# First version of the DLRM tower kernel: embedding gathers, split-precision bilinear pair interaction spread over five engines, and the three-layer top MLP, in raw Bass with hand-written semaphores

A Trainium2 kernel in raw Bass, reviewed for correctness before it was run.

## The reference

~~~python
import numpy as np
import jax
import jax.numpy as jnp
def _softmax(x, axis=-1):
    return jax.nn.softmax(x, axis=axis)
def _gelu(x):
    return jax.nn.gelu(x, approximate=True)
def _silu(x):
    return jax.nn.silu(x)
def _sigmoid(x):
    return jax.nn.sigmoid(x)
def _layernorm(x, axis=-1, eps=1e-05):
    m = jnp.mean(x, axis=axis, keepdims=True)
    v = jnp.var(x, axis=axis, keepdims=True)
    return (x - m) / jnp.sqrt(v + eps)
def _scatter_add(tgt, idx, src, axis=0):
    return tgt.at[idx].add(src)
def _segment_sum(src, seg, n):
    return jax.ops.segment_sum(src, seg, n)
kernel_name = 'mk_dlrm_tower_d1_rec_r8_258692'
def setup_inputs(seed: int=0):
    np.random.seed(seed)
    _w = jnp.asarray
    def _rec_inputs():
        import jax
        import jax.numpy as jnp
        _tk = jax.random.key(seed)
        dense_ctx = jax.random.normal(jax.random.fold_in(_tk, 190), (512, 16), jnp.float32)
        ids = jnp.stack([jax.random.randint(jax.random.fold_in(_tk, 200 + f), (512,), 0, v, jnp.int32) for f, v in enumerate([1000, 1000, 1250, 1250, 12500, 1250, 12500, 125000, 125000, 1250, 1250, 12500, 12500, 1250, 125000, 12500, 1000, 1000, 1000, 12500, 1000, 1250, 1000, 1250, 12500, 12500, 1000, 1250, 1000, 1000, 1000, 1000])], axis=1)
        tbl_0 = 0.05 * jax.random.normal(jax.random.fold_in(_tk, 500 + 0), (1000, 64), jnp.float32)
        tbl_1 = 0.05 * jax.random.normal(jax.random.fold_in(_tk, 500 + 1), (1000, 64), jnp.float32)
        tbl_2 = 0.05 * jax.random.normal(jax.random.fold_in(_tk, 500 + 2), (1250, 64), jnp.float32)
        tbl_3 = 0.05 * jax.random.normal(jax.random.fold_in(_tk, 500 + 3), (1250, 64), jnp.float32)
        tbl_4 = 0.05 * jax.random.normal(jax.random.fold_in(_tk, 500 + 4), (12500, 64), jnp.float32)
        tbl_5 = 0.05 * jax.random.normal(jax.random.fold_in(_tk, 500 + 5), (1250, 64), jnp.float32)
        tbl_6 = 0.05 * jax.random.normal(jax.random.fold_in(_tk, 500 + 6), (12500, 64), jnp.float32)
        tbl_7 = 0.05 * jax.random.normal(jax.random.fold_in(_tk, 500 + 7), (125000, 64), jnp.float32)
        tbl_8 = 0.05 * jax.random.normal(jax.random.fold_in(_tk, 500 + 8), (125000, 64), jnp.float32)
        tbl_9 = 0.05 * jax.random.normal(jax.random.fold_in(_tk, 500 + 9), (1250, 64), jnp.float32)
        tbl_10 = 0.05 * jax.random.normal(jax.random.fold_in(_tk, 500 + 10), (1250, 64), jnp.float32)
        tbl_11 = 0.05 * jax.random.normal(jax.random.fold_in(_tk, 500 + 11), (12500, 64), jnp.float32)
        tbl_12 = 0.05 * jax.random.normal(jax.random.fold_in(_tk, 500 + 12), (12500, 64), jnp.float32)
        tbl_13 = 0.05 * jax.random.normal(jax.random.fold_in(_tk, 500 + 13), (1250, 64), jnp.float32)
        tbl_14 = 0.05 * jax.random.normal(jax.random.fold_in(_tk, 500 + 14), (125000, 64), jnp.float32)
        tbl_15 = 0.05 * jax.random.normal(jax.random.fold_in(_tk, 500 + 15), (12500, 64), jnp.float32)
        tbl_16 = 0.05 * jax.random.normal(jax.random.fold_in(_tk, 500 + 16), (1000, 64), jnp.float32)
        tbl_17 = 0.05 * jax.random.normal(jax.random.fold_in(_tk, 500 + 17), (1000, 64), jnp.float32)
        tbl_18 = 0.05 * jax.random.normal(jax.random.fold_in(_tk, 500 + 18), (1000, 64), jnp.float32)
        tbl_19 = 0.05 * jax.random.normal(jax.random.fold_in(_tk, 500 + 19), (12500, 64), jnp.float32)
        tbl_20 = 0.05 * jax.random.normal(jax.random.fold_in(_tk, 500 + 20), (1000, 64), jnp.float32)
        tbl_21 = 0.05 * jax.random.normal(jax.random.fold_in(_tk, 500 + 21), (1250, 64), jnp.float32)
        tbl_22 = 0.05 * jax.random.normal(jax.random.fold_in(_tk, 500 + 22), (1000, 64), jnp.float32)
        tbl_23 = 0.05 * jax.random.normal(jax.random.fold_in(_tk, 500 + 23), (1250, 64), jnp.float32)
        tbl_24 = 0.05 * jax.random.normal(jax.random.fold_in(_tk, 500 + 24), (12500, 64), jnp.float32)
        tbl_25 = 0.05 * jax.random.normal(jax.random.fold_in(_tk, 500 + 25), (12500, 64), jnp.float32)
        tbl_26 = 0.05 * jax.random.normal(jax.random.fold_in(_tk, 500 + 26), (1000, 64), jnp.float32)
        tbl_27 = 0.05 * jax.random.normal(jax.random.fold_in(_tk, 500 + 27), (1250, 64), jnp.float32)
        tbl_28 = 0.05 * jax.random.normal(jax.random.fold_in(_tk, 500 + 28), (1000, 64), jnp.float32)
        tbl_29 = 0.05 * jax.random.normal(jax.random.fold_in(_tk, 500 + 29), (1000, 64), jnp.float32)
        tbl_30 = 0.05 * jax.random.normal(jax.random.fold_in(_tk, 500 + 30), (1000, 64), jnp.float32)
        tbl_31 = 0.05 * jax.random.normal(jax.random.fold_in(_tk, 500 + 31), (1000, 64), jnp.float32)
        _rk = jax.random.fold_in(_tk, 7)
        W_top1 = 0.0441942 * jax.random.normal(jax.random.fold_in(_tk, 801), (512, 512), jnp.float32)
        W_top2 = 0.0441942 * jax.random.normal(jax.random.fold_in(_tk, 802), (512, 256), jnp.float32)
        W_top3 = 0.0625 * jax.random.normal(jax.random.fold_in(_tk, 803), (256, 1), jnp.float32)
        b_top1 = jnp.zeros((512,), jnp.float32)
        b_top2 = jnp.zeros((256,), jnp.float32)
        return (dense_ctx, ids, tbl_0, tbl_1, tbl_2, tbl_3, tbl_4, tbl_5, tbl_6, tbl_7, tbl_8, tbl_9, tbl_10, tbl_11, tbl_12, tbl_13, tbl_14, tbl_15, tbl_16, tbl_17, tbl_18, tbl_19, tbl_20, tbl_21, tbl_22, tbl_23, tbl_24, tbl_25, tbl_26, tbl_27, tbl_28, tbl_29, tbl_30, tbl_31, W_top1, b_top1, W_top2, b_top2, W_top3)
    dense_ctx, ids, tbl_0, tbl_1, tbl_2, tbl_3, tbl_4, tbl_5, tbl_6, tbl_7, tbl_8, tbl_9, tbl_10, tbl_11, tbl_12, tbl_13, tbl_14, tbl_15, tbl_16, tbl_17, tbl_18, tbl_19, tbl_20, tbl_21, tbl_22, tbl_23, tbl_24, tbl_25, tbl_26, tbl_27, tbl_28, tbl_29, tbl_30, tbl_31, W_top1, b_top1, W_top2, b_top2, W_top3 = _rec_inputs()
    def _L0_rec_setup():
        import jax, jax.numpy as jnp
        import numpy as np
        B = 256
        NUM_FIELDS = 32
        EMBED = 64
        P = NUM_FIELDS * (NUM_FIELDS - 1) // 2
        _ROW, _COL = np.triu_indices(NUM_FIELDS, k=1)
        ROW_IDX = jnp.asarray(_ROW, dtype=jnp.int32)
        COL_IDX = jnp.asarray(_COL, dtype=jnp.int32)
        key = jax.random.key(seed)
        k1, k2 = jax.random.split(key)
        emb_inputs = jax.random.normal(k1, (B, NUM_FIELDS, EMBED), dtype=jnp.float32)
        fan_in = P * EMBED
        fan_out = EMBED
        std = float(np.sqrt(2.0 / (fan_in + fan_out)))
        kernel = jax.random.normal(k2, (EMBED, P, EMBED), dtype=jnp.float32) * std
        return {'emb_inputs': emb_inputs, 'kernel': kernel}
    _L0_rec_all = _L0_rec_setup()
    _L0_rec_in = {k: v for k, v in _L0_rec_all.items() if k in ('kernel',)}
    del _L0_rec_all
    return {'dense_ctx': dense_ctx, 'ids': ids, 'tbl_0': tbl_0, 'tbl_1': tbl_1, 'tbl_2': tbl_2, 'tbl_3': tbl_3, 'tbl_4': tbl_4, 'tbl_5': tbl_5, 'tbl_6': tbl_6, 'tbl_7': tbl_7, 'tbl_8': tbl_8, 'tbl_9': tbl_9, 'tbl_10': tbl_10, 'tbl_11': tbl_11, 'tbl_12': tbl_12, 'tbl_13': tbl_13, 'tbl_14': tbl_14, 'tbl_15': tbl_15, 'tbl_16': tbl_16, 'tbl_17': tbl_17, 'tbl_18': tbl_18, 'tbl_19': tbl_19, 'tbl_20': tbl_20, 'tbl_21': tbl_21, 'tbl_22': tbl_22, 'tbl_23': tbl_23, 'tbl_24': tbl_24, 'tbl_25': tbl_25, 'tbl_26': tbl_26, 'tbl_27': tbl_27, 'tbl_28': tbl_28, 'tbl_29': tbl_29, 'tbl_30': tbl_30, 'tbl_31': tbl_31, 'W_top1': W_top1, 'b_top1': b_top1, 'W_top2': W_top2, 'b_top2': b_top2, 'W_top3': W_top3, 'L0_rec_kernel': _L0_rec_in['kernel']}
def reference(dense_ctx, ids, tbl_0, tbl_1, tbl_2, tbl_3, tbl_4, tbl_5, tbl_6, tbl_7, tbl_8, tbl_9, tbl_10, tbl_11, tbl_12, tbl_13, tbl_14, tbl_15, tbl_16, tbl_17, tbl_18, tbl_19, tbl_20, tbl_21, tbl_22, tbl_23, tbl_24, tbl_25, tbl_26, tbl_27, tbl_28, tbl_29, tbl_30, tbl_31, W_top1, b_top1, W_top2, b_top2, W_top3, L0_rec_kernel):
    import jax
    import jax.numpy as jnp
    def _L0_rec_ref(emb_inputs, kernel):
        import jax, jax.numpy as jnp
        import numpy as np
        B = 256
        NUM_FIELDS = 32
        EMBED = 64
        P = NUM_FIELDS * (NUM_FIELDS - 1) // 2
        _ROW, _COL = np.triu_indices(NUM_FIELDS, k=1)
        ROW_IDX = jnp.asarray(_ROW, dtype=jnp.int32)
        COL_IDX = jnp.asarray(_COL, dtype=jnp.int32)
        p = emb_inputs[:, ROW_IDX]
        q = emb_inputs[:, COL_IDX]
        return jnp.einsum('bne,hne,bnh->bn', p, kernel, q)
    e = jnp.stack([tbl_0[ids[:, 0]], tbl_1[ids[:, 1]], tbl_2[ids[:, 2]], tbl_3[ids[:, 3]], tbl_4[ids[:, 4]], tbl_5[ids[:, 5]], tbl_6[ids[:, 6]], tbl_7[ids[:, 7]], tbl_8[ids[:, 8]], tbl_9[ids[:, 9]], tbl_10[ids[:, 10]], tbl_11[ids[:, 11]], tbl_12[ids[:, 12]], tbl_13[ids[:, 13]], tbl_14[ids[:, 14]], tbl_15[ids[:, 15]], tbl_16[ids[:, 16]], tbl_17[ids[:, 17]], tbl_18[ids[:, 18]], tbl_19[ids[:, 19]], tbl_20[ids[:, 20]], tbl_21[ids[:, 21]], tbl_22[ids[:, 22]], tbl_23[ids[:, 23]], tbl_24[ids[:, 24]], tbl_25[ids[:, 25]], tbl_26[ids[:, 26]], tbl_27[ids[:, 27]], tbl_28[ids[:, 28]], tbl_29[ids[:, 29]], tbl_30[ids[:, 30]], tbl_31[ids[:, 31]]], axis=1)
    z = _L0_rec_ref(e, L0_rec_kernel)
    z = z.reshape(z.shape[0], -1)
    h = jnp.concatenate([z, dense_ctx], axis=1)
    h = jnp.maximum(h @ W_top1 + b_top1, 0.0)
    h = jnp.maximum(h @ W_top2 + b_top2, 0.0)
    y = h @ W_top3
    return y
_drawn_inputs = setup_inputs
def setup_inputs(seed=0):
    import zlib
    import numpy as np
    out = dict(_drawn_inputs(seed))
    spreads = {'b_top1': (0.0, 0.1), 'b_top2': (0.0, 0.1)}
    factors = {'tbl_0': 8.0,
     'tbl_1': 8.0,
     'tbl_2': 8.0,
     'tbl_3': 8.0,
     'tbl_4': 8.0,
     'tbl_5': 8.0,
     'tbl_6': 8.0,
     'tbl_7': 8.0,
     'tbl_8': 8.0,
     'tbl_9': 8.0,
     'tbl_10': 8.0,
     'tbl_11': 8.0,
     'tbl_12': 8.0,
     'tbl_13': 8.0,
     'tbl_14': 8.0,
     'tbl_15': 8.0,
     'tbl_16': 8.0,
     'tbl_17': 8.0,
     'tbl_18': 8.0,
     'tbl_19': 8.0,
     'tbl_20': 8.0,
     'tbl_21': 8.0,
     'tbl_22': 8.0,
     'tbl_23': 8.0,
     'tbl_24': 8.0,
     'tbl_25': 8.0,
     'tbl_26': 8.0,
     'tbl_27': 8.0,
     'tbl_28': 8.0,
     'tbl_29': 8.0,
     'tbl_30': 8.0,
     'tbl_31': 8.0,
     'L0_rec_kernel': 8.0}
    for name, (base, spread) in spreads.items():
        noise = np.random.default_rng([zlib.crc32(name.encode()), seed]).standard_normal(out[name].shape)
        drawn = base * np.exp(spread * noise) if base else spread * noise
        out[name] = jnp.asarray(drawn.astype(out[name].dtype))
    for name, factor in factors.items():
        out[name] = (out[name] * factor).astype(out[name].dtype)
    return out
~~~

## The kernel

A first version; none has passed the check yet.

The kernel computes all 496 bilinear field interactions for 512 samples in four tiles of 128, then runs the top MLP. The interaction weights and the transposed embeddings are each split into a high and a low fp32r part. Stacking the weight halves on the two partition halves lets two fp32r matmuls give nearly fp32 products. Row sums of the products are shared among VectorE, ScalarE and TensorE by a static cost plan, and the tower of one tile is interleaved with the pieces of the next.

~~~python
from contextlib import ExitStack
import concourse.bass as bass
from concourse import mybir
FP32 = mybir.dt.float32
FP32R = mybir.dt.float32r
INT32 = mybir.dt.int32
ALU = mybir.AluOpType
ACT = mybir.ActivationFunctionType
AX_X = mybir.AxisListType.X
P = 128
FIELDS = 32
EMB = 64
NPAIR = FIELDS * (FIELDS - 1) // 2
GROUP = 4
NGROUP = FIELDS // GROUP
KCOLS = NPAIR * EMB
KCHUNK = 16
CW = KCOLS // KCHUNK
HW = CW // 2
BANK = 512
PIECE = 2 * BANK
SLOTS = 3
PRODS = 6
RAWS = 3
PART = 8
def pair_column(i, j):
    return j * (j - 1) // 2 + i
def plan_pieces():
    pieces = [[(1, 0, 1), (2, 0, 2), (3, 0, 3)], [(4, 0, 4), (5, 0, 5)], [(6, 0, 6), (7, 0, 7)]]
    for j in range(8, FIELDS):
        pieces.append([(j, 0, min(j, 16))])
        if j > 16:
            pieces.append([(j, 16, j)])
    return pieces
def plan_reductions(pieces, last_tile):
    load = {"V": 0.0, "A": 0.0, "T": 0.0}
    kinds = []
    for k, piece in enumerate(pieces):
        n = sum(i1 - i0 for _, i0, i1 in piece)
        load["V"] += 0.0667 * n + 0.068 * len(piece) + 0.09
        load["T"] += 0.056 * n + 0.12
        load["A"] += 0.12
        cost = {"V": 0.0667 * n + 0.068, "A": 0.24 * n, "T": 0.11 * n}
        can = ["V", "A"] + (["T"] if n >= 12 else [])
        if last_tile and k >= len(pieces) - 3:
            can = ["V"]
        best = min(can, key=lambda e: load[e] + cost[e])
        load[best] += cost[best]
        if best == "T":
            load["V"] += 0.2
        kinds.append(best)
    return kinds
def dlrm_tower(nc, dense, ids, tables, k_raw, w1, b1, w2, b2, w3, ident_in, y_out):
    TILES = ids.shape[1]
    D1 = w1.shape[2]
    D2 = w2.shape[2]
    A1, A2 = w1.shape[1], w2.shape[1]
    M1, M2 = D1 // P, D2 // P
    NDENSE = dense.shape[2]
    pieces = plan_pieces()
    NP = len(pieces)
    kinds = [plan_reductions(pieces, t == TILES - 1) for t in range(TILES)]
    width = [sum(i1 - i0 for _, i0, i1 in piece) for piece in pieces]
    col0 = [pair_column(piece[0][1], piece[0][0]) for piece in pieces]
    group_of = [piece[0][0] // GROUP for piece in pieces]
    first_piece = [group_of.index(g) for g in range(NGROUP)]
    chunk_of = [-(-(col0[k] + width[k]) * EMB // CW) - 1 for k in range(NP)]
    def count(kind, t, k):
        n = sum(kinds[s].count(kind) for s in range(t))
        return n + kinds[t][:k + 1].count(kind)
    with ExitStack() as ctx:
        def sb(name, shape, dt=FP32):
            return ctx.enter_context(nc.sbuf_tensor(name, shape, dt))
        def psum(name, shape):
            return ctx.enter_context(nc.psum_tensor(name, shape, FP32))
        def sem(name):
            return ctx.enter_context(nc.semaphore(name))
        ksplit = sb("ksplit", [P, KCOLS], FP32R)
        early = sb("early", [P, max(RAWS * HW, A1 * D1 + A2 * D2)])
        kraw = early[:, 0:RAWS * HW].rearrange("p (s n) -> p s n", s=RAWS)
        w1_sb = early[:, 0:A1 * D1].rearrange("p (a m) -> p a m", a=A1)
        w2_sb = early[:, A1 * D1:A1 * D1 + A2 * D2].rearrange("p (a m) -> p a m", a=A2)
        ids_sb = sb("ids_sb", [P, TILES, FIELDS], INT32)
        emb = sb("emb", [P, 2, FIELDS, EMB])
        twice = sb("twice", [P, 2, GROUP, 2, EMB])
        qhi = sb("qhi", [P, 2, GROUP * P], FP32R)
        qlo = sb("qlo", [P, 2, GROUP * P], FP32R)
        prod = sb("prod", [P, PRODS, PIECE])
        z = sb("z", [P, TILES, D1])
        junk = sb("junk", [P, EMB])
        ident = sb("ident", [P, P])
        w3_sb = sb("w3_sb", [P, M2])
        b1_sb = sb("b1_sb", [P, M1])
        b2_sb = sb("b2_sb", [P, M2])
        act_t = sb("act_t", [P, D1])
        h1_t = sb("h1_t", [P, D1])
        h2_t = sb("h2_t", [P, D2])
        y_sb = sb("y_sb", [1, TILES * P])
        ps_t = psum("ps_t", [P, SLOTS, PIECE])
        ps_q = psum("ps_q", [P, GROUP * P])
        ps_m = psum("ps_m", [P, BANK])
        ids_in = sem("ids_in")
        ident_sem = sem("ident_sem")
        weights_in = sem("weights_in")
        dense_in = sem("dense_in")
        raw_in = [sem(f"raw_in{s}") for s in range(RAWS)]
        emb_in = [[sem(f"emb_in{b}_{g}") for g in range(NGROUP)] for b in range(2)]
        khi_done = sem("khi_done")
        klo_done = sem("klo_done")
        twice_done = sem("twice_done")
        turned = sem("turned")
        qhi_done = sem("qhi_done")
        qlo_done = sem("qlo_done")
        pairs_done = sem("pairs_done")
        mult_done = sem("mult_done")
        vsum_done = sem("vsum_done")
        asum_done = sem("asum_done")
        tsum_done = sem("tsum_done")
        tfinal_done = sem("tfinal_done")
        tower_mm = sem("tower_mm")
        tower_act = sem("tower_act")
        y_stored = sem("y_stored")
        TOWER = 4
        TOWER_AT = [6, 9, 12, 15]
        T_LAG = 3
        F_LAG = 4
        def side_steps(t, k):
            steps = []
            if t < TILES and k - T_LAG >= 0 and kinds[t][k - T_LAG] == "T":
                steps.append(("T", t, k - T_LAG))
            if t > 0 and k < T_LAG and kinds[t - 1][NP + k - T_LAG] == "T":
                steps.append(("T", t - 1, NP + k - T_LAG))
            if t > 0 and k in TOWER_AT:
                steps.append(("M", t - 1, TOWER_AT.index(k)))
            return steps
        users = [u for t in range(TILES + 1) for k in range(NP if t < TILES else TOWER_AT[-1] + 1)
                 for u in side_steps(t, k)]
        assert len(set(users)) == len(users)
        def wait_ps_m_free(pe, user):
            n = users.index(user)
            if n == 0:
                return
            kind, t, k = users[n - 1]
            if kind == "T":
                pe.wait_ge(tfinal_done, count("T", t, k))
            else:
                pe.wait_ge(tower_act, t * TOWER + k + 1)
        K_AHEAD = 4
        def chunks_at(k):
            if k < 0:
                return range(0, K_AHEAD)
            return range(K_AHEAD + k, K_AHEAD + k + 1) if K_AHEAD + k < KCHUNK else range(0)
        block = ctx.enter_context(nc.Block())
        @block.sync
        def _(sp):
            sp.dma_start(ids_sb[:], ids).then_inc(ids_in, 16)
            for c in range(KCHUNK):
                if c >= RAWS:
                    sp.wait_ge(klo_done, c - RAWS + 1)
                sp.dma_start(kraw[:, c % RAWS, :], k_raw[c]).then_inc(raw_in[c % RAWS], 16)
                if c == 0:
                    sp.dma_start(ident[:], ident_in).then_inc(ident_sem, 16)
            sp.dma_start(z[:, :, NPAIR:NPAIR + NDENSE], dense).then_inc(dense_in, 16)
            sp.wait_ge(klo_done, KCHUNK)
            sp.dma_start(w1_sb, w1).then_inc(weights_in, 16)
            sp.dma_start(w2_sb, w2).then_inc(weights_in, 16)
            sp.dma_start(w3_sb[:], w3).then_inc(weights_in, 16)
            sp.dma_start(b1_sb[:], b1).then_inc(weights_in, 16)
            sp.dma_start(b2_sb[:], b2).then_inc(weights_in, 16)
            sp.wait_ge(tower_act, TILES * TOWER)
            sp.dma_start(y_out, y_sb[:]).then_inc(y_stored, 16)
            sp.wait_ge(y_stored, 16)
        @block.gpsimd
        def _(pool):
            pool.wait_ge(ids_in, 16)
            for t in range(TILES):
                if t >= 2:
                    pool.wait_ge(mult_done, (t - 1) * NP)
                for f in range(FIELDS):
                    pool.indirect_dma_start(
                        emb[:, t % 2, f, :], None, tables[f],
                        bass.IndirectOffsetOnAxis(ap=ids_sb[:, t, f:f + 1], axis=0),
                    ).then_inc(emb_in[t % 2][f // GROUP], 16)
        def wait_emb(eng, t, g):
            eng.wait_ge(emb_in[t % 2][g], 16 * GROUP * (t // 2 + 1))
        @block.scalar
        def _(act):
            def split_chunk(c):
                act.wait_ge(raw_in[c % RAWS], 16 * (c // RAWS + 1))
                for half in range(2):
                    o = c * CW + half * HW
                    rows = slice(half * 64, half * 64 + 64)
                    last = act.activation(ksplit[rows, o:o + HW], kraw[rows, c % RAWS, :], ACT.Copy)
                last.then_inc(khi_done, 1)
            def double_rows(n):
                t, g = divmod(n, NGROUP)
                wait_emb(act, t, g)
                if n >= 2:
                    act.wait_ge(turned, n - 1)
                src = emb[:, t % 2, GROUP * g:GROUP * (g + 1), :]
                act.activation(twice[:, n % 2], src.unsqueeze(2).broadcast_to([P, GROUP, 2, EMB]),
                               ACT.Copy).then_inc(twice_done, 1)
            def high_q(n):
                t, g = divmod(n, NGROUP)
                act.wait_ge(turned, n + 1)
                if n >= 2:
                    s, h = divmod(n - 2, NGROUP)
                    act.wait_ge(pairs_done, s * NP + (first_piece[h + 1] if h + 1 < NGROUP else NP))
                act.activation(qhi[:, n % 2], ps_q[:], ACT.Copy).then_inc(qhi_done, 1)
            def tower(t, step):
                act.wait_ge(tower_mm, t * TOWER + step + 1)
                if step == 0:
                    last = act.activation(act_t[:], ps_m[:], ACT.Copy)
                elif step == 1:
                    act.wait_ge(weights_in, 80)
                    for m in range(M1):
                        last = act.activation(h1_t[:, m * P:(m + 1) * P], ps_m[:, m * P:(m + 1) * P],
                                              ACT.Relu, bias=b1_sb[:, m:m + 1])
                elif step == 2:
                    for m in range(M2):
                        last = act.activation(h2_t[:, m * P:(m + 1) * P], ps_m[:, m * P:(m + 1) * P],
                                              ACT.Relu, bias=b2_sb[:, m:m + 1])
                else:
                    last = act.activation(y_sb[:, t * P:(t + 1) * P], ps_m[0:1, 0:P], ACT.Copy)
                last.then_inc(tower_act, 1)
            def sum_piece(t, k):
                act.wait_ge(mult_done, t * NP + k + 1)
                for c in range(width[k]):
                    src = prod[:, (t * NP + k) % PRODS, c * EMB:(c + 1) * EMB]
                    last = act.activation(junk[:], src, ACT.Copy, accum_out=z[:, t, col0[k] + c:col0[k] + c + 1])
                last.then_inc(asum_done, 1)
            for c in chunks_at(-1):
                split_chunk(c)
            double_rows(0)
            high_q(0)
            for t in range(TILES):
                for k in range(NP):
                    g = group_of[k]
                    n = t * NGROUP + g + 1
                    if t > 0 and k in TOWER_AT:
                        tower(t - 1, TOWER_AT.index(k))
                    if k == first_piece[g] and n < TILES * NGROUP:
                        double_rows(n)
                    if k == first_piece[g] and n < TILES * NGROUP:
                        high_q(n)
                    if t == 0:
                        for c in chunks_at(k):
                            split_chunk(c)
                    if kinds[t][k] == "A":
                        sum_piece(t, k)
            for step in range(TOWER):
                tower(TILES - 1, step)
        @block.vector
        def _(dve):
            def split_chunk(c):
                dve.wait_ge(khi_done, c + 1)
                for half in range(2):
                    o = c * CW + half * HW
                    rows = slice(half * 64, half * 64 + 64)
                    other = slice(64 - half * 64, 128 - half * 64)
                    last = dve.tensor_tensor(ksplit[other, o:o + HW], kraw[rows, c % RAWS, :],
                                             ksplit[rows, o:o + HW], ALU.subtract)
                last.then_inc(klo_done, 1)
            def low_q(n):
                dve.wait_ge(qhi_done, n + 1)
                dve.tensor_tensor(qlo[:, n % 2], ps_q[:], qhi[:, n % 2], ALU.subtract).then_inc(qlo_done, 1)
            def multiply(t, k):
                n = t * NP + k
                if n >= PRODS:
                    s, h = divmod(n - PRODS, NP)
                    done = {"V": vsum_done, "A": asum_done, "T": tsum_done}[kinds[s][h]]
                    dve.wait_ge(done, count(kinds[s][h], s, h))
                dve.wait_ge(pairs_done, n + 1)
                o = 0
                for j, i0, i1 in pieces[k]:
                    w = (i1 - i0) * EMB
                    last = dve.tensor_tensor(
                        prod[:, n % PRODS, o:o + w], ps_t[:, n % SLOTS, o:o + w],
                        emb[:, t % 2, i0:i1, :].rearrange("p i e -> p (i e)"), ALU.mult)
                    o += w
                last.then_inc(mult_done, 1)
            def sum_piece(t, k):
                dve.wait_ge(mult_done, t * NP + k + 1)
                src = prod[:, (t * NP + k) % PRODS, 0:width[k] * EMB].rearrange("p (n e) -> p n e", e=EMB)
                dve.tensor_reduce(z[:, t, col0[k]:col0[k] + width[k]], src, AX_X, ALU.add).then_inc(vsum_done, 1)
            def finish_sum(t, k):
                dve.wait_ge(tsum_done, count("T", t, k))
                src = ps_m[:, 0:width[k] * PART].rearrange("p (n r) -> p n r", r=PART)
                dve.tensor_reduce(z[:, t, col0[k]:col0[k] + width[k]], src, AX_X, ALU.add).then_inc(tfinal_done, 1)
            for c in chunks_at(-1):
                split_chunk(c)
            low_q(0)
            for t in range(TILES):
                for k in range(NP):
                    multiply(t, k)
                    if t == 0:
                        for c in chunks_at(k):
                            split_chunk(c)
                    for lag, kind, do in ((1, "V", sum_piece), (F_LAG, "T", finish_sum)):
                        s, h = divmod(t * NP + k - lag, NP)
                        if s >= 0 and kinds[s][h] == kind:
                            do(s, h)
                    g = group_of[k]
                    n = t * NGROUP + g + 1
                    if k == first_piece[g] and n < TILES * NGROUP:
                        low_q(n)
            t = TILES - 1
            for lag, kind, do in ((F_LAG, "T", finish_sum), (1, "V", sum_piece)):
                for h in range(NP - lag, NP):
                    if kinds[t][h] == kind:
                        do(t, h)
        @block.tensor
        def _(pe):
            def turn(n):
                pe.wait_ge(twice_done, n + 1)
                if n >= 1:
                    pe.wait_ge(qlo_done, n)
                for f in range(GROUP):
                    last = pe.transpose(ps_q[:, f * P:(f + 1) * P],
                                        twice[:, n % 2, f].rearrange("p a e -> p (a e)"), ident[:])
                last.then_inc(turned, 1)
            def bilinear(t, k):
                n = t * NP + k
                if k == first_piece[group_of[k]]:
                    pe.wait_ge(qlo_done, t * NGROUP + group_of[k] + 1)
                if t == 0:
                    pe.wait_ge(klo_done, chunk_of[k] + 1)
                if n >= SLOTS:
                    pe.wait_ge(mult_done, n - SLOTS + 1)
                q = (t * NGROUP + group_of[k]) % 2
                o = 0
                for j, i0, i1 in pieces[k]:
                    f = j % GROUP
                    i = i0
                    while i < i1:
                        w = min((i1 - i) * EMB, BANK - o % BANK)
                        src = pair_column(i, j) * EMB
                        dst = ps_t[:, n % SLOTS, o:o + w]
                        pe.matmul(dst, qhi[:, q, f * P:(f + 1) * P], ksplit[:, src:src + w],
                                  start=True, stop=False)
                        last = pe.matmul(dst, qlo[:, q, f * P:(f + 1) * P], ksplit[:, src:src + w],
                                         start=False, stop=True)
                        o += w
                        i += w // EMB
                last.then_inc(pairs_done, 1)
            def sum_piece(t, k):
                wait_ps_m_free(pe, ("T", t, k))
                pe.wait_ge(mult_done, t * NP + k + 1)
                w = width[k]
                src = prod[:, (t * NP + k) % PRODS, 0:w * EMB].rearrange("p (n s r) -> p s n r", n=w, r=PART)
                dst = ps_m[:, 0:w * PART].rearrange("p (n r) -> p n r", r=PART)
                for s in range(EMB // PART):
                    last = pe.matmul(dst, ident[:], src[:, s], start=(s == 0), stop=(s == EMB // PART - 1))
                last.then_inc(tsum_done, 1)
            def tower(t, step):
                wait_ps_m_free(pe, ("M", t, step))
                if step == 0:
                    pe.wait_ge(vsum_done, count("V", t, NP - 1))
                    pe.wait_ge(asum_done, count("A", t, NP - 1))
                    pe.wait_ge(tfinal_done, count("T", t, NP - 1))
                    pe.wait_ge(dense_in, 16)
                    for a in range(A1):
                        last = pe.transpose(ps_m[:, a * P:(a + 1) * P], z[:, t, a * P:(a + 1) * P], ident[:])
                elif step == 1:
                    pe.wait_ge(weights_in, 80)
                    pe.wait_ge(tower_act, t * TOWER + step)
                    for m in range(M1):
                        for a in range(A1):
                            last = pe.matmul(ps_m[:, m * P:(m + 1) * P], w1_sb[:, a, m * P:(m + 1) * P],
                                             act_t[:, a * P:(a + 1) * P], start=(a == 0), stop=(a == A1 - 1))
                elif step == 2:
                    pe.wait_ge(tower_act, t * TOWER + step)
                    for m in range(M2):
                        for a in range(A2):
                            last = pe.matmul(ps_m[:, m * P:(m + 1) * P], w2_sb[:, a, m * P:(m + 1) * P],
                                             h1_t[:, a * P:(a + 1) * P], start=(a == 0), stop=(a == A2 - 1))
                else:
                    pe.wait_ge(tower_act, t * TOWER + step)
                    for a in range(M2):
                        last = pe.matmul(ps_m[0:1, 0:P], w3_sb[:, a:a + 1], h2_t[:, a * P:(a + 1) * P],
                                         start=(a == 0), stop=(a == M2 - 1))
                last.then_inc(tower_mm, 1)
            def side(t, k):
                for kind, s, what in side_steps(t, k):
                    (sum_piece if kind == "T" else tower)(s, what)
            pe.wait_ge(ident_sem, 16)
            turn(0)
            for t in range(TILES):
                for k in range(NP):
                    bilinear(t, k)
                    g = group_of[k]
                    n = t * NGROUP + g + 1
                    if k == first_piece[g] and n < TILES * NGROUP:
                        turn(n)
                    side(t, k)
            for k in range(TOWER_AT[-1] + 1):
                side(TILES, k)
def kernel(dense_ctx, ids, W_top1, b_top1, W_top2, b_top2, W_top3, L0_rec_kernel, **tbls):
    import numpy as np
    import concourse.bacc as bacc
    from concourse.bass_utils import run_bass_kernel_spmd
    batch = ids.shape[0]
    tiles = batch // P
    row, col = np.triu_indices(FIELDS, k=1)
    order = np.lexsort((row, col))
    k = np.asarray(L0_rec_kernel)[:, order, :].reshape(EMB, KCHUNK, 2, HW)
    w1 = np.asarray(W_top1)
    w1 = np.concatenate([w1[:NPAIR][order], w1[NPAIR:]], axis=0)
    w2 = np.asarray(W_top2)
    def by_partition(a):
        return np.ascontiguousarray(a.reshape(-1, P, a.shape[1]).transpose(1, 0, 2))
    ins = {
        "dense": by_partition(np.asarray(dense_ctx)),
        "ids": by_partition(np.asarray(ids)),
        **{f"tbl_{f}": np.ascontiguousarray(tbls[f"tbl_{f}"]) for f in range(FIELDS)},
        "k_raw": np.ascontiguousarray(k.transpose(1, 2, 0, 3).reshape(KCHUNK, P, HW)),
        "w1": by_partition(w1),
        "b1": np.ascontiguousarray(np.asarray(b_top1).reshape(-1, P).T),
        "w2": by_partition(w2),
        "b2": np.ascontiguousarray(np.asarray(b_top2).reshape(-1, P).T),
        "w3": np.ascontiguousarray(np.asarray(W_top3).reshape(-1, P).T),
        "identity": np.eye(P, dtype=np.float32),
    }
    nc = bacc.Bacc("TRN2", target_bir_lowering=False, num_devices=1)
    ap = {n: nc.dram_tensor(n, a.shape, mybir.dt.from_np(a.dtype), kind="ExternalInput").ap() for n, a in ins.items()}
    y = nc.dram_tensor("y", (1, batch), FP32, kind="ExternalOutput").ap()
    dlrm_tower(nc, ap["dense"], ap["ids"], [ap[f"tbl_{f}"] for f in range(FIELDS)], ap["k_raw"], ap["w1"], ap["b1"],
               ap["w2"], ap["b2"], ap["w3"], ap["identity"], y)
    out = run_bass_kernel_spmd(nc, [ins], core_ids=[0])
    return out.results[0]["y"].reshape(batch, 1)
~~~

## The check

The check is the build for the chip, then a run in the instruction-level simulator with its race detector on. The run must end, and the outputs must be finite and agree with the reference within bounds. The ways it can end:

A. it passes
B. a data race: two accesses to the same memory (SBUF, PSUM or DRAM) that nothing orders, a PSUM bank conflict among them
C. a semaphore race: a wait that different increments can meet, or an increment or clear that is not ordered with a wait and can change what the wait sees
D. deadlock or hang: instructions wait on each other for ever, whether the build finds the cycle, the simulator stops, or the run times out
E. NaN or inf turns up in an output or on the way
F. wrong values: finite, but they differ from the reference by more than the check allows
G. a read of memory that was never written or still holds another tile's data, or an access out of bounds
H. the build refuses the kernel: no space, an operand or instruction that the hardware rules do not allow, or a check of the builder such as low-precision accumulation
I. the chip stops the program with an error

## The review, before the run

**Sizes.** `TILES` is 4, `NP` is 42, and `first_piece` is 0, 1, 3, 7, 11, 18, 26, 34. `ksplit` takes 126,976 bytes per partition, and all SBUF tensors together about 209,200. The Trainium skill's SBUF page gives about 208 KiB (212,992) usable, so they fit narrowly. PSUM is 6 + 1 + 1 banks, exactly eight.

**`ps_m` handover (least trust).** TensorE uses one bank for "T" sums and tower steps, in the order of `users`.
- `side_steps(t, k)` can put `("T", t, k-3)` directly before `("M", t-1, ..)`. The tower step would then wait for `tfinal_done` of piece k-3.
- VectorE finishes that piece only at iteration k+1 (`F_LAG = 4`), after `multiply(t, k+1)`. That multiply needs `bilinear(t, k+1)`, which TensorE issues after `side(t, k)`. This would be a cycle.
- It occurs if piece 3, 6, 9 or 12 is "T". Pieces 3 and 6 have widths 8 and 11, below the limit of 12.
- The greedy plan runs V, A, T, A, V, V, A, T, T, then piece 9. There V ends at 12.33, A at 11.28 and T at 12.80, so A is chosen.
- Pieces 10 and 11 go to V and T. At piece 12, V ends at 17.34, A at 15.48 and T at 17.77, so A is chosen again.
- The cycle is therefore not built. The predecessors of the tower steps interleaved with the pieces of the next tile are piece 2 (finished at iteration 6), tower step 0, piece 8 (finished at 12) and piece 11 (finished at 15). Each finish needs only a `bilinear` already issued.
- Consecutive "T" pieces m and m+1 are safe. TensorE waits at m+4 after `bilinear(m+4)`, and VectorE finishes m in that iteration.

**ScalarE order.** `tower(t-1, i)` at iteration k needs VectorE through k. That needs prod slots only through k-6, which earlier iterations have released. `high_q`, `turn` and `low_q` at one iteration form a chain with no return edge.

**Buffers.**
- `ps_t`: `pe.wait_ge(mult_done, n - SLOTS + 1)` covers reuse of the three slots.
- `ps_q`: `turn(n)` waits for `qlo_done` n. `low_q` follows `qhi_done`, so the two readers are also apart.
- `qhi`/`qlo`: `high_q(n)` waits for `pairs_done` of group n-2, and `low_q(n)` inherits that order.
- `twice`: `turned >= n-1` means transpose n-2 has been done.
- `prod`: each multiply waits for the count of the engine that consumed piece n-6.
- `emb`: the gather for tile t waits for `mult_done >= (t-1)*NP`. VectorE reads `emb` without its own wait, but `pairs_done` follows `wait_emb` for every group up to the current one.
- `early`: weights overwrite `kraw` only after `klo_done` reaches 16. Each raw slot is reloaded after `klo_done` c-2.
- `z`: pieces cover columns 0 to 495, and the dense DMA covers the last 16.
- `junk` is rewritten by successive ScalarE instructions with no wait. It is never read and one engine writes it in order, so only a very strict detector would object.

**Semaphores.** `emb_in` reaches 64 per round from four gathers, and the wait asks for 64 or 128. `weights_in` waits for all 80. `raw_in` has one load in flight per slot. The skill's DMA page warns about partial counts, and every wait here asks for the full total. All other semaphores have one incrementing engine.

**PSUM bits.** Each start/stop pair finishes before the next start in its bank. A later start clears bits but not data, as the skill's PSUM page states. No matmul output crosses a bank, because `BANK - o % BANK` caps `w`.

**Layout and numerics.** `order` sorts by column then row, matching `pair_column`, and `w1` is permuted alike. `k_raw` puts h on 64 rows per half. High and low parts sit on opposite halves, and `twice` duplicates q, so the sum is the full product. `chunk_of` never outruns the chunks already split. The two SBUF inputs of the low split start on the same partition.

**Remaining doubt.** Builder signatures, `accum_out` with Copy, and the detector's view of `junk` cannot be proven from the code.

Chances: A 63%, B 9%, C 3%, D 7%, E 3%, F 5%, G 2%, H 7%, I 1%.

Forecast: A.

## The result

The version failed with a data race.

~~~text
RaceCondition: Single-core race (core 0)
WRITE(junk) without proper synchronization with prior op WRITE(junk) which is Activation instruction #19, but this WRITE is only synchronized with Activation instructions through #15.
Prior Instruction I-517 : ACT Activation wait:S[mult_done]>=2 out=[dt.float32@junk_set:[[64, 128], [1, 64]], dt.float32@z_set+6:[[2048, 128], [1, 1]]] in=[dt.float32@prod_set+1024:[[6144, 128], [1, 64]], 0, 1, 0] func=ActivationFunctionType.Copy 
Current Instruction I-518 : ACT Activation out=[dt.float32@junk_set:[[64, 128], [1, 64]], dt.float32@z_set+7:[[2048, 128], [1, 1]]] in=[dt.float32@prod_set+1088:[[6144, 128], [1, 64]], 0, 1, 0] func=ActivationFunctionType.Copy 
~~~

## The repair

A later version passed the same check. Against the failing version:

~~~diff
--- before.py
+++ after.py
@@ -87,7 +87,6 @@
         qlo = sb("qlo", [P, 2, GROUP * P], FP32R)
         prod = sb("prod", [P, PRODS, PIECE])
         z = sb("z", [P, TILES, D1])
-        junk = sb("junk", [P, EMB])
         ident = sb("ident", [P, P])
         w3_sb = sb("w3_sb", [P, M2])
         b1_sb = sb("b1_sb", [P, M1])
@@ -227,7 +226,7 @@
                 act.wait_ge(mult_done, t * NP + k + 1)
                 for c in range(width[k]):
                     src = prod[:, (t * NP + k) % PRODS, c * EMB:(c + 1) * EMB]
-                    last = act.activation(junk[:], src, ACT.Copy, accum_out=z[:, t, col0[k] + c:col0[k] + c + 1])
+                    last = act.activation(src, src, ACT.Copy, accum_out=z[:, t, col0[k] + c:col0[k] + c + 1])
                 last.then_inc(asum_done, 1)
             for c in chunks_at(-1):
                 split_chunk(c)
~~~

## Which parts matter

Each of these was run through the same check:

- only the part of the repair at lines 230 to 230 (from `last = act.activation(junk[:], src, ACT.Copy, accum_out=z[:, t, col0[k`) of the failing version: passed the check

## Why

**The lines.** ScalarE's `sum_piece` runs `for c in range(width[k])`. Each trip issues `last = act.activation(junk[:], src, ACT.Copy, accum_out=...)`. The source slice and the `accum_out` column move with `c`, but the main output `junk[:]` does not. Every trip rewrites the same 64 floats on 128 partitions. The only wait stands before the loop, `act.wait_ge(mult_done, t * NP + k + 1)`. The only increment is on the last instruction, `last.then_inc(asum_done, 1)`, and ScalarE never waits on it. No semaphore stands between one trip and the next.

**Which trip the message shows.** I-517 waits for `S[mult_done]>=2`, so `t * NP + k + 1` is 2, which gives t = 0, k = 1. It writes `z_set+6`. Piece 1 starts with field 4, and `pair_column(0, 4)` is 4·3/2 + 0 = 6, so this is `c` = 0. I-518 writes `z_set+7` and reads `prod_set+1088`, 64 elements after I-517's +1024. That is `c` = 1 of the same piece, and it shows no wait.

**Counting Activations, starting from 1.**
- `chunks_at(-1)` gives four chunks of two halves: #1 to #8.
- `double_rows(0)` and `high_q(0)`: #9 and #10.
- Iteration k = 0, `double_rows(1)` and `high_q(1)`: #11 and #12. Chunk 4: #13 and #14. Piece 0 is not summed on ScalarE, or the count would not fit.
- Iteration k = 1, `double_rows(2)`: #15. `high_q(2)`: #16. Chunk 5: #17 and #18.
- The first `sum_piece` Activation is #19, which agrees with the message.

**Why "through #15".** `high_q(2)` waits for `turned` to reach 3. The transpose that raises it waited for `twice_done` 3, which #15 raised. So ScalarE has proof that #15 finished.

`mult_done` at 2 adds nothing later. VectorE waits for `khi_done` 6 (#18) and `qhi_done` 3 (#16) only after `multiply(0, 1)` in its own program. I-518 therefore has no proof that #19 finished. The detector does not take ScalarE's program order as that proof, and it reports two unordered writes to `junk`.

**The repair.** Line 230 changes the output to `src`, giving `act.activation(src, src, ACT.Copy, ...)`. The slices `c * EMB:(c + 1) * EMB` are disjoint, so no two trips write the same bytes. The in-place write follows VectorE's product through the `mult_done` wait. The slot is rewritten only after `multiply` waits for `asum_done`. No other engine reads the products of an "A" piece, so what the Copy leaves in the slot does not reach a result.

Line 230 alone passed the check. It removes the overlapping writes rather than hiding them. Deleting `junk = sb("junk", [P, EMB])` only frees 256 bytes per partition and has nothing to do with the failure.

**Not settled.** A wait after each trip would probably also satisfy the detector (not run). A separate scratch slice per `c` would still be rewritten by the next "A" piece, and that reuse would need an order of its own. The message names only the first pair. The same loop has the same pattern in every "A" piece of width above 1, and any later report is not shown.

## On a chip

Harm on a chip is unlikely. The code never reads `junk`, so whichever write lands last changes no result, and the sums go to different `z` columns. This rests on the code; no chip run is shown.

## The review in hindsight

The review named the exact place and still chose A. Its sentence was: "`junk` is rewritten by successive ScalarE instructions with no wait. It is never read and one engine writes it in order, so only a very strict detector would object."

Both reasons in it are true of the code, but neither settles the race. "Never read" bears on wrong values, not on a race between two writes. "One engine writes it in order" was taken as ordering for the detector, although the stated check runs with the race detector on and the code gives the second write no semaphore to rest on.

The code itself marked this place as different. The ScalarE and VectorE loops that issue several instructions under one increment (`split_chunk`, `tower`, `multiply`) write a different slice on each trip. Buffers that are rewritten later, such as `act_t`, `twice` and `qhi`, have a chain through another engine in between. On these two engines, `junk[:]` alone is constant in the loop variable with nothing between the trips.

Nothing else that the review cleared failed in this check: the repaired version, which differs only around `junk`, passed. The forecast plan was also right that piece 1 goes to ScalarE, as `z_set+6` shows.

## What to carry to other kernels

In raw semaphore code, look in every ScalarE and VectorE loop for an output that does not depend on the loop variable, scratch outputs of accumulating instructions included. The detector reported two such ScalarE writes although they were in program order and never read. Give each trip its own destination and check what orders the next reuse of that destination; writing in place over source slices that nobody else needs passed here. The Trainium skill's VectorE page (VectorE: DVE Perf Modes) supports the same caution where data is read: consecutive same-engine instructions without a semaphore were measured to read stale values.
